# A change to a kernel

A Trainium2 kernel in raw Bass. Each change is traced through the code before it is run; then its result is given, and at the end why.

## The inputs

The reference program's inputs, by name, type and shape:

~~~text
x: float32 [2, 512, 128]
ctx_1024: float32 [2, 154, 128]
mask_BxSxS2_bk0: bool [2, 512, 154]
L0_xattn_Wq: float32 [128, 128]
L0_xattn_bq: float32 [128]
L0_xattn_Wk: float32 [128, 128]
L0_xattn_bk: float32 [128]
L0_xattn_Wv: float32 [128, 128]
L0_xattn_bv: float32 [128]
L0_xattn_Wo: float32 [128, 128]
L0_xattn_bo: float32 [128]
L0_ffn_gate_w: float32 [8, 128]
L0_ffn_ln_w: float32 [128]
L0_ffn_ln_b: float32 [128]
L0_ffn_fc1s: float32 [8, 512, 128]
L0_ffn_b1s: float32 [8, 512]
L0_ffn_fc2s: float32 [8, 128, 512]
L0_ffn_b2s: float32 [8, 128]
L1_xattn_W_attn: float32 [128, 256]
L1_ffn_Wr: float32 [128, 32]
L1_ffn_br: float32 [32]
L1_ffn_Wg_s: float32 [128, 64]
L1_ffn_bg_s: float32 [64]
L1_ffn_Wu_s: float32 [128, 64]
L1_ffn_bu_s: float32 [64]
L1_ffn_Wd_s: float32 [64, 128]
L1_ffn_bd_s: float32 [128]
L1_ffn_Wg: float32 [32, 128, 64]
L1_ffn_bg: float32 [32, 64]
L1_ffn_Wu: float32 [32, 128, 64]
L1_ffn_bu: float32 [32, 64]
L1_ffn_Wd: float32 [32, 64, 128]
L1_ffn_bd: float32 [32, 128]
~~~

## The kernel

This version passes the check below. Parts that the changes do not touch are left out, as marked.

~~~python
from contextlib import ExitStack
import numpy as np
import concourse.bass as bass
from concourse import mybir
P = 128
D = 128
B, S = 2, 512
T = B * S // P
TB = T // B
SK = 154
HEADS, DH = 16, 8
HH = HEADS // 2
FLAT = HH * SK
NBLK = -(-FLAT // P)
HW = HH * DH
COMBOS = 2 * B
E0, F0 = 8, 512
FT = F0 // P
CAP = B * S // E0
E1, I1, TOP = 32, 64, 8
PAIRS = E1 // 2 + 1
LOOPS = PAIRS // 3
GW = 3 * P + P
REC = GW + 2
EPS = 1e-5
ROUGH_AT = (1, 3, 6, 7)
SECOND_PICKS = {0: (0, 2), 1: (2, 5), 2: (5, T)}
VGROUPS = ((0, 4), (4, 8), (8, NBLK))
SHIFTS = [28, 24, 20, 16, 12, 8, 4, 0]
MASKED = -3.0e38
NOSLOT = 200.0
# ... lines 32 to 36 left out
ALU = mybir.AluOpType
ACT = mybir.ActivationFunctionType
AX = mybir.AxisListType
PACK = {}
# ... lines 41 to 46 left out
NPACK = _at
def build(nc, x_d, ctx2_d, ctxk_d, mask_d, watt_d, ind_d, pack_d, rows_d, gate_d, fc1_d, fc2_d, wout_d, wr_d, rec_d,
          bd_d, out_d):
    with ExitStack() as ctx:
        def sb(name, shape, dt=F32):
            return ctx.enter_context(nc.sbuf_tensor(name, shape, dt))
        def sem(name):
            return ctx.enter_context(nc.semaphore(name))
# ... lines 55 to 67 left out
        bank = ctx.enter_context(nc.psum_tensor("bank", [P, 8, 512], F32))
# ... lines 69 to 75 left out
        watt = sb("watt", [P, 6, D])
# ... lines 77 to 83 left out
        def const(name):
            return pack[:, PACK[name][0]:PACK[name][1]]
# ... lines 86 to 89 left out
        qa, qb, ka, kb = lay(arena_a, ([P, 2, S], [P, 2, S], [P, 2, NBLK * P], [P, 2, NBLK * P]))
# ... lines 91 to 97 left out
        vraw, vaug, pT = lay(arena_c, ([P, NBLK, D], [P, B, 2, NBLK, P], [P, 3, S]))
        ind = pT[HW:HW + HH, :, :].rearrange("p a b -> p (a b)")[:, 0:NBLK * P]
        ygT, hid, aff, ex, left, wsel, wT, wrow, slotT, sm = lay(arena_c, (
            [P, E0 * P], [P, 2, FT, P], [P, T, E1], [P, T, E1], [P, T, E1], [P, T, E1], [E1, T * P],
            [2 * E0, E0 * P], [E0, T * P // 2], [P, T, SK]))
# ... lines 103 to 118 left out
        xn = sb("xn", [P, T, D])
# ... lines 120 to 122 left out
        khi, klo = lay(arena_e, ([P, 2, B, SK], [P, 2, B, SK]))
        ohi, olo = lay(arena_e, ([P, E0, D], [P, E0, D]))
        smax = sb("smax", [P, COMBOS * TB, HH])
        osb = sb("osb", [P, S])
        att = sb("att", [P, S])
        attT = sb("attT", [P, S])
        x1 = sb("x1", [P, T, D])
# ... lines 130 to 159 left out
        bias = sb("bias", [P, 3, 2])
        def f32(ap):
            return ap.bitcast(F32)
        L = {n: sem("ld_" + n) for n in ("x0", "x1", "ctx2", "watt", "pack", "rows", "gate", "fc1", "fc2", "ctxa",
                                          "ctxb", "mask", "wout", "wr", "bd", "ind")}
        names = """var_ready rstd_ready consts_ready xn_ready xnT_psum xnT_ready q_psum qhi_ready qlo_ready k_psum
        kT_ready khi_ready klo_ready ka_first kb_ind expanded v_psum vraw_ready vaug_ready rough_done max_done
        mT_psum mT_ready score_psum exp_done pv_done o_psum osb_ready rsum_done att_ready attT_ready proj_psum xbo_ready
        pad_zero x1_ready y0_ready y0T_psum y0T_ready logit_psum lgsub_ready lgexp_ready sc_ready screp_ready srep_psum srep_ready
        count_ready ok_ready nok_psum delta_ready prefix_ready cand_ready thr_psum gteq_ready pre_psum slot_ready
        pick_ready yh_ready yhi_ready ylo_ready res_ready gath_psum ygT_ready wrow_psum wrow_ready w_psum w_ready
        esel_ready slotT_psum slotT_ready slotb_psum fc1_psum hid_ready schi_ready sclo_ready
        fc2_psum ohi_ready olo_ready pickT_ready scat_psum scT_ready back_psum x2_ready
        y2_ready y2T_psum y2T_ready s1_psum keep_ready sm_ready negmax_ready p1_ready p1n_ready p1T_psum p1T_ready
        co_psum co_ready o1_psum x3_ready y3_ready y3T_psum y3T_ready y3hi_ready y3lo_ready
        lr_psum aff0_ready ex_ready wsel_ready wT_psum wT_ready w3_ready w3ones_ready bdhi_ready bdlo_ready rec_ready0 rec_ready1 rec_ready2 split_ready
        bias_ready rec_asked split_begun gate_psum upw_psum sil_ready gu_ready hh_ready hhi_ready hlo_ready down_done y_psum yT_ready
        warm_done outT_psum out_ready stored dve_chain""".split()
        Z = {n: sem(n) for n in names}
        block = ctx.enter_context(nc.Block())
        @block.sync
        def _(sp):
            sp.dma_start(x[:, 0:TB], x_d[:, 0:TB]).then_inc(L["x0"], 16)
            sp.dma_start(watt[:, :, :], watt_d).then_inc(L["watt"], 16)
            sp.dma_start(x[:, TB:], x_d[:, TB:]).then_inc(L["x1"], 16)
            sp.dma_start(rows[:, :], rows_d).then_inc(L["rows"], 16)
            sp.dma_start(gate[:, :], gate_d).then_inc(L["gate"], 16)
            sp.dma_start(fc1[:, :, :], fc1_d).then_inc(L["fc1"], 16)
            sp.dma_start(fc2[:, :, :, :], fc2_d).then_inc(L["fc2"], 16)
            sp.dma_start(mask[:, :, :], mask_d).then_inc(L["mask"], 16)
            sp.dma_start(ctxa[:, :, :], ctxk_d[0:P]).then_inc(L["ctxa"], 16)
            sp.dma_start(ctxb[:, :, :], ctxk_d[P:SK]).then_inc(L["ctxb"], 16)
            sp.dma_start(wout[:, :, :], wout_d).then_inc(L["wout"], 16)
            sp.dma_start(wr[:, :], wr_d).then_inc(L["wr"], 16)
            sp.dma_start(bd[:, :], bd_d).then_inc(L["bd"], 16)
            for n in range(3):
                sp.dma_start(rec[:, n, :], rec_d[n]).then_inc(Z["rec_ready%d" % n], 16)
            with sp.Fori(1, LOOPS) as m:
                for u in range(3):
                    sp.wait_ge(Z["split_ready"], m * 3 + (u - 2))
                    sp.sem_inc(Z["rec_asked"], 1)
                    sp.dma_start(rec[:, u, :], rec_d[bass.ds(m * 3 + u, 1)].rearrange("o p c -> (o p) c"))\
                        .then_inc(Z["rec_ready%d" % u], 16)
            for n in range(3 * LOOPS, PAIRS):
                sp.wait_ge(Z["split_ready"], n - 2)
                sp.dma_start(rec[:, n % 3, :], rec_d[n]).then_inc(Z["rec_ready%d" % (n % 3)], 16)
            for b in range(B):
                sp.wait_ge(Z["out_ready"], b + 1)
                sp.dma_start(out_d[:, b * TB:(b + 1) * TB], out[:, b * TB:(b + 1) * TB]).then_inc(Z["stored"], 16)
            sp.wait_ge(Z["stored"], 16 * B)
        @block.gpsimd
        def _(pool):
            rstds = [0]
            def rsqrt():
                rstds[0] += 1
                pool.wait_ge(Z["var_ready"], rstds[0])
                h = (rstds[0] - 1) % 2
                pool.tensor_tensor(rstd[:, h], vareps[:, h], neghalf[:, :], ALU.pow).then_inc(Z["rstd_ready"], 1)
# ... lines 218 to 220 left out
            pool.memset(ka[:, :, FLAT:].bitcast(F32), 0.0).then_inc(Z["pad_zero"], 1)
            pool.memset(kb[:, :, FLAT:].bitcast(F32), 0.0).then_inc(Z["pad_zero"], 1)
            pool.wait_ge(Z["consts_ready"], 3)
            rsqrt()
            pool.wait_ge(Z["rstd_ready"], 1)
            pool.wait_ge(Z["pad_zero"], 2)
            expansions = [0]
            def expand(dst, src, c, rows):
                b, g = c // 2, c % 2
                expansions[0] += 1
                if expansions[0] > 1:
                    pool.wait_ge(Z["expanded"], expansions[0] - 1)
                pool.tensor_tensor(dst[0:rows, c % 2, 0:FLAT].rearrange("p (h k) -> p h k", h=HH),
                                   f32(src[0:rows, g, b, None, :]).broadcast_to([rows, HH, SK]),
                                   const("headmask")[0:rows, :, None].broadcast_to([rows, HH, SK]),
                                   ALU.mult).then_inc(Z["expanded"], 1)
            def values(b):
                pool.wait_ge(Z["vraw_ready"], 3 * (b + 1))
                for g in range(2):
                    v = vaug[:, b, g, :, :].rearrange("p i (a h d) -> p i a h d", a=2, h=HH)
                    pool.tensor_tensor(v[:, :, g], vraw[:, :, g * HW:(g + 1) * HW].rearrange("p i (h d) -> p i h d", h=HH),
                                       vm[:, :, :, None].broadcast_to([P, NBLK, HH, DH]), ALU.mult)\
                        .then_inc(Z["vaug_ready"], 1)
            vm = const("vmask").rearrange("p (i h) -> p i h", i=NBLK)
            pool.wait_ge(Z["klo_ready"], 1)
            expand(kb, klo, 0, HW)
            pool.wait_ge(Z["expanded"], 1)
            for b in range(B):
                for g in range(2):
                    v = vaug[:, b, g, :, :].rearrange("p i (a h d) -> p i a h d", a=2, h=HH)
                    pool.tensor_copy(v[:, :, 1 - g], vm[:, :, :, None].broadcast_to([P, NBLK, HH, DH]))\
                        .then_inc(Z["pad_zero"], 1)
                if b == 0:
                    values(0)
                    expand(ka, khi, 1, P)
                    expand(kb, klo, 1, HW)
                    rsqrt()
            for c in range(2, COMBOS):
                if c == 2:
                    pool.wait_ge(L["x0"], 16)
                    pool.wait_ge(L["x1"], 16)
                    pool.tensor_tensor(x1[:, :, :], x[:, :, :], const("bo")[:, None, :].broadcast_to([P, T, D]),
                                       ALU.add).then_inc(Z["xbo_ready"], 1)
                pool.wait_ge(Z["o_psum"], c - 1)
                expand(ka, khi, c, P)
# ... lines 266 to 269 left out
            rsqrt()
            rsqrt()
            rsqrt()
            rsqrt()
            pool.wait_ge(Z["y0_ready"], 2 * TB)
            pool.tensor_tensor(res[:, :, :], x1[:, :, :], y0[:, :, :], ALU.add).then_inc(Z["res_ready"], 1)
            pool.memset(sm[:, :, :], MASKED).then_inc(Z["pad_zero"], 1)
            pool.wait_ge(Z["yhi_ready"], 1)
            pool.tensor_tensor(ylo[:, :, :], xn[:, :, :], f32(yhi[:, :, :]), ALU.subtract).then_inc(Z["ylo_ready"], 1)
            pool.wait_ge(Z["schi_ready"], 1)
            pool.tensor_tensor(schl[:, :, E0:], sc[:, :, :], f32(schl[:, :, 0:E0]), ALU.subtract)\
                .then_inc(Z["sclo_ready"], 1)
            pool.wait_ge(Z["gath_psum"], 2)
# ... lines 283 to 291 left out
            def split(u):
                pool.tensor_copy(whi[:, u, :], rec[:, u, 0:GW])\
                    .then_inc(Z["bias_ready"], 1)
                pool.tensor_copy(bias[:, u, :], rec[:, u, GW:REC]).then_inc(Z["bias_ready"], 1)
            def split_lo(u):
                pool.tensor_tensor(wlo[:, u, :], rec[:, u, 0:3 * P], f32(whi[:, u, 0:3 * P]), ALU.subtract)\
                    .then_inc(Z["split_ready"], 1)
# ... lines 299 to 320 left out
        def _(dve):
            chain = [0]
            def link(ins):
                chain[0] += 1
                ins.then_inc(Z["dve_chain"], 1)
                dve.wait_ge(Z["dve_chain"], chain[0])
            norms = [0]
            def measure(src, t0):
                h = norms[0] % 2
                norms[0] += 1
                for i in range(TB):
                    ins = dve.bn_stats(stats[:, h, i, :], src[:, t0 + i, :])
                link(ins)
                for i in range(TB):
                    ins = dve.bn_aggr(mv[:, h, i, :], stats[:, h, i, :])
                link(ins)
                dve.tensor_scalar_add(vareps[:, h], mv[:, h, :, 1], EPS).then_inc(Z["var_ready"], 1)
                return norms[0]
            def center(n, src, dst, t0, done):
                h = (n - 1) % 2
                dve.wait_ge(Z["rstd_ready"], n)
                for i in range(TB):
                    dve.tensor_scalar(dst[:, t0 + i, :], src[:, t0 + i, :], mv[:, h, i, 0:1], rstd[:, h, i:i + 1],
                                      ALU.subtract, ALU.mult).then_inc(Z[done], 1)
            def norm(src, dst, t0, done):
                center(measure(src, t0), src, dst, t0, done)
# ... lines 347 to 349 left out
            dve.wait_ge(Z["kT_ready"], 2)
            dve.tensor_copy(khi[:, :, :, :], kT[:, :, :, :]).then_inc(Z["khi_ready"], 1)
            dve.wait_ge(Z["khi_ready"], 1)
            dve.tensor_tensor(klo[:, :, :, :], kT[:, :, :, :], f32(khi[:, :, :, :]), ALU.subtract)\
# ... lines 354 to 358 left out
            def q_lo(c):
                dve.wait_ge(Z["qhi_ready"], 2 * c + 2)
                dve.scalar_tensor_tensor(qa[HW:P, c % 2, :], bank[HW:P, 6, :], const("bq")[HW:P, c % 2:c % 2 + 1],
                                         f32(qa[HW:P, c % 2, :]), ALU.add, ALU.subtract)\
                    .then_inc(Z["qlo_ready"], 1)
            def maxima(c, i):
                n = c * TB + i
                c0 = 3 * 512 * (i % 2) if c == 0 else 0
                dve.wait_ge(Z["rough_done"], n + 1)
                dve.tensor_reduce(smax[:, n, :], flat[:, c0:c0 + FLAT].rearrange("p (h k) -> p h k", h=HH), AX.X, ALU.max)\
                    .then_inc(Z["max_done"], 1)
            def normalise(c):
                g = c % 2
                own, other = slice(g * HW, (g + 1) * HW), slice((1 - g) * HW, (2 - g) * HW)
                dve.wait_ge(Z["osb_ready"], c + 1)
                if c >= 2:
                    dve.wait_ge(Z["attT_ready"], 1)
                dve.reciprocal(att[own, :], osb[other, :]).then_inc(Z["rsum_done"], 1)
                dve.wait_ge(Z["rsum_done"], c + 1)
                dve.tensor_tensor(att[own, :], osb[own, :], att[own, :], ALU.mult).then_inc(Z["att_ready"], 1)
            def residual(b):
                dve.wait_ge(Z["proj_psum"], b + 1)
                dve.wait_ge(Z["xbo_ready"], 1)
                v = x1[:, b * TB:(b + 1) * TB, :].rearrange("p t d -> p (t d)")
                dve.tensor_tensor(v, bank[:, 7, :], v, ALU.add).then_inc(Z["x1_ready"], 1)
            q_lo(0)
            for i in range(TB):
                maxima(0, i)
            dve.wait_ge(L["x1"], 16)
            norm(x, xn, TB, "xn_ready")
            dve.tensor_copy(trib[:, :], const("tri")).then_inc(Z["consts_ready"], 1)
            dve.tensor_copy(groupb[:, :], const("group")).then_inc(Z["consts_ready"], 1)
            def logit_bank(b):
                return bank[:, (2, 6)[b], 0:TB * E0].rearrange("p (t e) -> p t e", t=TB)
            def gate_shift(b):
                ts = slice(b * TB, (b + 1) * TB)
                dve.wait_ge(Z["logit_psum"], b + 1)
                link(dve.tensor_reduce(small[:, 0, ts], logit_bank(b), AX.X, ALU.max))
                dve.tensor_tensor(lg[:, ts], logit_bank(b), small[:, 0, ts, None].broadcast_to([P, TB, E0]), ALU.subtract)\
                    .then_inc(Z["lgsub_ready"], 1)
            def gate_scores(b):
                ts = slice(b * TB, (b + 1) * TB)
                dve.wait_ge(Z["lgexp_ready"], b + 1)
                link(dve.tensor_reduce(small[:, 1, ts], lg[:, ts], AX.X, ALU.add))
                link(dve.reciprocal(small[:, 2, ts], small[:, 1, ts]))
                dve.tensor_tensor(sc[:, ts], lg[:, ts], small[:, 2, ts, None].broadcast_to([P, TB, E0]), ALU.mult)\
                    .then_inc(Z["sc_ready"], 1)
                dve.wait_ge(Z["sc_ready"], b + 1)
                dve.tensor_copy(screp[:, ts], sc[:, ts, :, None].broadcast_to([P, TB, E0, P // E0]))\
                    .then_inc(Z["screp_ready"], 1)
            for c in range(COMBOS):
                if c + 1 < COMBOS:
                    q_lo(c + 1)
                    for i in range(TB):
                        if c and i == 1:
                            normalise(c - 1)
                        maxima(c + 1, i)
                    if c == 2:
                        residual(0)
            normalise(2)
            dve.wait_ge(Z["x1_ready"], 1)
            norm(x1, y0, 0, "y0_ready")
            dve.wait_ge(Z["y0_ready"], TB)
            norm(y0, xn, 0, "yh_ready")
            gate_shift(0)
            dve.wait_ge(L["mask"], 16)
            dve.tensor_scalar(keep[:, :, :], mask[:, :, :], 0.0, None, ALU.is_equal).then_inc(Z["keep_ready"], 1)
            gate_scores(0)
            normalise(COMBOS - 1)
            residual(1)
            dve.wait_ge(Z["x1_ready"], 2)
            norm(x1, y0, TB, "y0_ready")
            dve.wait_ge(Z["y0_ready"], T)
            n = measure(y0, TB)
            gate_shift(1)
            center(n, y0, xn, TB, "yh_ready")
            gate_scores(1)
            dve.memset(prefix[:, :], 0).then_inc(Z["prefix_ready"], 1)
            dve.wait_ge(Z["prefix_ready"], 1)
            dve.wait_ge(Z["srep_ready"], 2)
            for k, shift in enumerate(SHIFTS):
                c = const("cand0") if k == 0 else cand[:, :].bitcast(F32)
                if k:
# ... lines 442 to 451 left out
                else:
                    dve.tensor_scalar(delta[:, 0:1], nok, -1.0, None, ALU.add).then_inc(Z["delta_ready"], 1)
                dve.tensor_scalar(delta[:, 1:2], nok, -1.0, float(1 << shift), ALU.add, ALU.mult)\
                    .then_inc(Z["delta_ready"], 1)
# ... lines 456 to 479 left out
            def picks(g, t):
                n = E0 // 2
                for e in range(g * n, (g + 1) * n):
                    ins = dve.tensor_scalar(pick[:, t, e, :], const("iota"), slot[:, t, e:e + 1], None, ALU.is_equal)
                ins.then_inc(Z["pick_ready"], 1)
            def picks_turned(e):
                for b in range(B):
                    if b and e >= 2:
                        low_out(e - 2)
                    dve.wait_ge(Z["slotb_psum"], 2 * e + b + 1)
                    dve.tensor_scalar(pickT[:, e, b * S:(b + 1) * S], bank[:, 5, :], const("row"), None, ALU.is_equal)\
                        .then_inc(Z["pickT_ready"], 1)
            def slot_scores(g):
                dve.wait_ge(Z["w_psum"], g + 1)
                n = E0 // 2
                dve.tensor_copy(wslot[:, g * n:(g + 1) * n], bank[:, 1, 0:n]).then_inc(Z["w_ready"], 1)
            def low_out(e):
                dve.wait_ge(Z["ohi_ready"], e + 1)
                dve.scalar_tensor_tensor(olo[:, e, :], bank[:, 4, 0:D], wslot[:, e:e + 1], f32(ohi[:, e, :]),
                                         ALU.mult, ALU.subtract).then_inc(Z["olo_ready"], 1)
            for t in range(T):
                picks(0, t)
# ... lines 502 to 512 left out
            for b in range(B):
                dve.wait_ge(Z["back_psum"], b + 1)
                dve.tensor_tensor(half(x2, b), bank[:, b, :], half(res, b), ALU.add).then_inc(Z["x2_ready"], 1)
                dve.wait_ge(Z["x2_ready"], b + 1)
                n.append(measure(x2, b * TB))
            for b in range(B):
                center(n[b], x2, xn, b * TB, "y2_ready")
            dve.wait_ge(Z["keep_ready"], 1)
            dve.wait_ge(Z["pad_zero"], 2)
            for b in range(B):
                t0 = b * TB
                dve.wait_ge(Z["s1_psum"], b + 1)
                dve.copy_predicated(sm[:, t0:t0 + 3, :], keep[:, t0:t0 + 3, :],
                                    bank[:, 2 + 2 * b, 0:3 * SK].rearrange("p (t k) -> p t k", t=3))
                link(dve.copy_predicated(sm[:, t0 + 3, :], keep[:, t0 + 3, :], bank[:, 3 + 2 * b, 0:SK]))
# ... lines 528 to 539 left out
            for b in range(B):
                dve.wait_ge(Z["o1_psum"], b + 1)
                dve.tensor_tensor(half(x3, b), bank[:, 2 + 2 * b, :], half(x2, b), ALU.add).then_inc(Z["x3_ready"], 1)
                dve.wait_ge(Z["x3_ready"], b + 1)
                n.append(measure(x3, b * TB))
# ... lines 545 to 576 left out
            def hidden(k, c, u, first=False):
                dve.wait_ge(Z["sil_ready"], k + 1)
                dve.wait_ge(Z["upw_psum"], k + 1)
                dve.scalar_tensor_tensor(gu[:, c, :], bank[:, 2 + c, :], bias[:, u, 1:2], sil[:, c, :],
                                         ALU.add, ALU.mult).then_inc(Z["gu_ready"], 1)
                if not first:
                    low_hidden(k - 1, 1 - c)
                dve.wait_ge(Z["gu_ready"], k + 1)
                dve.tensor_tensor(hh[:, c, :], gu[:, c, :], bank[:, 4 + c, :], ALU.mult).then_inc(Z["hh_ready"], 1)
            def low_hidden(k, c):
                dve.wait_ge(Z["hhi_ready"], k + 1)
                dve.tensor_tensor(hlo[:, c, :], hh[:, c, :], f32(hhi[:, c, :]), ALU.subtract)\
                    .then_inc(Z["hlo_ready"], 1)
# ... lines 590 to 604 left out
        def _(act):
# ... lines 606 to 609 left out
            for g in range(2):
                act.wait_ge(Z["k_psum"], g + 1)
                act.activation(kT[:, g, :, :].rearrange("p b k -> p (b k)"), bank[:, 3 + g, 0:B * SK], ACT.Identity,
                               bias=const("bk")[:, g:g + 1]).then_inc(Z["kT_ready"], 1)
            def turned(b):
                act.wait_ge(Z["xnT_psum"], b + 1)
                act.copy(xnT[:, b * S:(b + 1) * S], bank[:, 6, :]).then_inc(Z["xnT_ready"], 1)
            def queries(c):
                act.wait_ge(Z["q_psum"], c + 1)
                bq = const("bq")[:, c % 2:c % 2 + 1]
                act.activation(qa[:, c % 2, :], bank[:, 6, :], ACT.Identity, bias=bq).then_inc(Z["qhi_ready"], 1)
                act.activation(qb[0:HW, c % 2, :], bank[0:HW, 6, :], ACT.Identity, bias=bq[0:HW])\
                    .then_inc(Z["qhi_ready"], 1)
            def values(b, r):
                if b and r == 0:
                    act.wait_ge(Z["vaug_ready"], 2 * b)
                i0, i1 = VGROUPS[r]
                act.wait_ge(Z["v_psum"], 3 * b + r + 1)
                act.copy(vraw[:, i0:i1, :].rearrange("p i d -> p (i d)"), bank[:, 6, 0:(i1 - i0) * P])\
                    .then_inc(Z["vraw_ready"], 1)
            def minus_max(c):
                act.wait_ge(Z["mT_psum"], c + 1)
                act.mul(qb[HW:HW + HH, c % 2, :], bank[0:HH, 7, :], -1.0).then_inc(Z["mT_ready"], 1)
            def with_bias(b):
                act.wait_ge(Z["att_ready"], 2 * (b + 1))
                act.activation(attT[:, :], att[:, :], ACT.Identity, bias=const("bv")).then_inc(Z["attT_ready"], 1)
            def outputs(c):
                act.wait_ge(Z["o_psum"], c + 1)
                if c:
                    act.wait_ge(Z["att_ready"], c)
                act.copy(osb[:, :], bank[:, 5, :]).then_inc(Z["osb_ready"], 1)
            def gate_input(b):
                act.wait_ge(Z["y0T_psum"], b + 1)
                act.copy(xnT[:, b * S:(b + 1) * S], bank[:, b, :]).then_inc(Z["y0T_ready"], 1)
            def gate_exp(b):
                act.wait_ge(Z["lgsub_ready"], b + 1)
                v = lg[:, b * TB:(b + 1) * TB, :]
                act.activation(v, v, ACT.Exp).then_inc(Z["lgexp_ready"], 1)
            def gate_rows(b):
                act.wait_ge(Z["srep_psum"], b + 1)
                act.copy(srep[:, b * S:(b + 1) * S], bank[:, 3 + b, :]).then_inc(Z["srep_ready"], 1)
            turned(0)
            queries(0)
            act.wait_ge(L["ind"], 16)
            act.wait_ge(Z["pad_zero"], 2)
            for n in range(2):
                act.copy(kb[HW:HW + HH, n, :], ind).then_inc(Z["kb_ind"], 1)
            for r in range(3):
                values(0, r)
            minus_max(0)
            for c in range(COMBOS):
                for i in range(NBLK):
                    n = c * NBLK + i
                    act.wait_ge(Z["score_psum"], n + 1)
                    if n >= 3:
                        act.wait_ge(*((Z["o_psum"], (n - 2) // NBLK) if (n - 2) % NBLK == 0 else
                                      (Z["pv_done"], n - 2 - (n - 3) // NBLK)))
                    elif n == 0:
# ... lines 668 to 670 left out
                    if c and i == 0:
                        outputs(c - 1)
                    if c + 1 < COMBOS and i == 0:
                        queries(c + 1)
                    if c == 3 and i == 7:
                        gate_input(0)
                    if c == 0 and i == 4:
                        turned(1)
                    if c == 1 and i in (2, 4, 6):
                        values(1, i // 2 - 1)
                    if c == 2 and i == 5:
                        with_bias(0)
                    if c + 1 < COMBOS and i == 8:
                        minus_max(c + 1)
            gate_exp(0)
            outputs(COMBOS - 1)
            gate_rows(0)
            with_bias(1)
            gate_input(1)
            gate_exp(1)
            gate_rows(1)
            act.wait_ge(Z["yh_ready"], T)
            act.copy(yhi[:, :, :], xn[:, :, :]).then_inc(Z["yhi_ready"], 1)
            act.wait_ge(Z["sc_ready"], 2)
            act.copy(schl[:, :, 0:E0], sc[:, :, :]).then_inc(Z["schi_ready"], 1)
            act.copy(esel[:, :].rearrange("p (e j) -> p e j", e=E0), ident[0:E0, 0:E0, None].broadcast_to([E0, E0, P]))\
                .then_inc(Z["esel_ready"], 1)
            act.activation(warm[:, :], neghalf[:, 0:1], ACT.Gelu_apprx_tanh).then_inc(Z["warm_done"], 1)
            for b in range(B):
                act.wait_ge(Z["slotT_psum"], b + 1)
                act.copy(slotT[:, b * S:(b + 1) * S], bank[0:E0, 6 + b, :]).then_inc(Z["slotT_ready"], 1)
            def gathered(g):
                cs = slice(g * S, (g + 1) * S)
                act.wait_ge(Z["gath_psum"], g + 1)
                act.activation(ygT[:, cs], bank[:, 0, :], ACT.Identity, bias=const("ln_b"), scale=const("ln_w"))\
                    .then_inc(Z["ygT_ready"], 1)
                act.wait_ge(Z["wrow_psum"], g + 1)
                act.copy(wrow[:, cs], bank[0:2 * E0, 1, :]).then_inc(Z["wrow_ready"], 1)
            def high_out(e):
                act.wait_ge(Z["fc2_psum"], e + 1)
                act.wait_ge(Z["w_ready"], 1 + 2 * e // E0)
                act.activation(ohi[:, e, :], bank[:, 4, 0:D], ACT.Copy, scale=wslot[:, e:e + 1])\
                    .then_inc(Z["ohi_ready"], 1)
# ... lines 714 to 750 left out
            def silu(k, c, u):
                act.wait_ge(Z["gate_psum"], k + 1)
                act.activation(sil[:, c, :], bank[:, c, :], ACT.Silu, bias=bias[:, u, 0:1]).then_inc(Z["sil_ready"], 1)
            def high_hidden(k, c, free=True):
                act.wait_ge(Z["hh_ready"], k + 1)
                if free:
                    act.wait_ge(Z["down_done"], k - 1)
                act.copy(hhi[:, c, :], hh[:, c, :]).then_inc(Z["hhi_ready"], 1)
            def act_step(k, c, u, free=True):
                act.wait_ge(Z["hh_ready"], k - 1)
                silu(k, c, u)
                high_hidden(k - 1, 1 - c, free)
# ... lines 763 to 782 left out
        def _(pe):
            def turn(dst, src, n=P):
                return pe.transpose(dst, src, ident[0:n, 0:n])
            free6 = [None]
            def take6(sem_, count):
                if free6[0]:
                    pe.wait_ge(*free6[0])
                free6[0] = (sem_, count)
# ... lines 791 to 796 left out
            def turned(b):
                take6(Z["xnT_ready"], b + 1)
                pe.wait_ge(Z["xn_ready"], TB * (b + 1))
                for i in range(TB):
                    ins = turn(bank[:, 6, i * P:(i + 1) * P], xn[:, b * TB + i, :])
                ins.then_inc(Z["xnT_psum"], 1)
            def queries(c):
                b, g = c // 2, c % 2
                take6(Z["qlo_ready"], c + 1)
                pe.wait_ge(Z["xnT_ready"], b + 1)
                pe.matmul(bank[:, 6, :], watt[:, g, :], xnT[:, b * S:(b + 1) * S], start=True, stop=True)\
                    .then_inc(Z["q_psum"], 1)
            def values(b, r):
                take6(Z["vraw_ready"], 3 * b + r + 1)
                i0, i1 = VGROUPS[r]
                for i in range(i0, i1):
                    o = (P * i) % SK
                    ins = pe.matmul(bank[:, 6, (i - i0) * D:(i - i0 + 1) * D], ctx2[:, b, o:o + P], watt[:, 4, :],
                                    start=True, stop=True)
                ins.then_inc(Z["v_psum"], 1)
            chunks = ((0, 512), (512, 1024), (1024, FLAT))
            def rough(c, i):
                n = c * TB + i
                c0 = 0
                if c:
                    pe.wait_ge(Z["max_done"], n)
                else:
                    c0 = 3 * 512 * (i % 2)
                    if i >= 2:
                        pe.wait_ge(Z["max_done"], i - 1)
                if i == 0:
                    pe.wait_ge(Z["qlo_ready"], c + 1)
                    if c:
                        pe.wait_ge(Z["expanded"], 2 * c)
                    else:
                        pe.wait_ge(Z["ka_first"], 1)
                for k0, k1 in chunks:
                    ins = pe.matmul(flat[:, c0 + k0:c0 + k1], qa[:, c % 2, i * P:(i + 1) * P], ka[:, c % 2, k0:k1],
                                    start=True, stop=True)
                ins.then_inc(Z["rough_done"], 1)
            def maxima(c):
                pe.wait_ge(Z["max_done"], TB * (c + 1))
                if c:
                    pe.wait_ge(Z["mT_ready"], c)
                if c == 3:
                    pe.wait_ge(Z["x1_ready"], 1)
                for i in range(TB):
                    ins = turn(bank[0:HH, 7, i * P:(i + 1) * P], smax[:, c * TB + i, :])
                ins.then_inc(Z["mT_psum"], 1)
            def scores(c, i):
# ... lines 847 to 849 left out
                if i == 0:
                    pe.wait_ge(Z["qhi_ready"], 2 * c + 2)
                    pe.wait_ge(Z["mT_ready"], c + 1)
                    pe.wait_ge(Z["expanded"], 2 * c + 1)
                    if c == 0:
                        pe.wait_ge(Z["kb_ind"], 2)
                        pe.wait_ge(Z["pad_zero"], 2)
                cols = slice(i * P, (i + 1) * P)
                pe.matmul(bank[:, 3 + n % 2, :], ka[:, c % 2, cols], qa[:, c % 2, :], start=True, stop=False)
                pe.matmul(bank[:, 3 + n % 2, :], kb[0:HW + HH, c % 2, cols], qb[0:HW + HH, c % 2, :],
                          start=False, stop=True).then_inc(Z["score_psum"], 1)
            def attend(c, i):
                b, g, n = c // 2, c % 2, c * NBLK + i
                if i == 0:
                    pe.wait_ge(Z["vaug_ready"], 2 * (b + 1))
                    pe.wait_ge(Z["pad_zero"], 2 + 2 * (b + 1))
                    if c:
                        pe.wait_ge(Z["osb_ready"], c)
                pe.wait_ge(Z["exp_done"], n + 1)
                ins = pe.matmul(bank[:, 5, :], vaug[:, b, g, i, :], pT[:, n % 3, :], start=(i == 0),
                                stop=(i == NBLK - 1))
                ins.then_inc(Z["o_psum"] if i == NBLK - 1 else Z["pv_done"], 1)
            def project(b):
                pe.wait_ge(Z["attT_ready"], b + 1)
                pe.wait_ge(Z["mT_ready"], 3 if b == 0 else 4)
                for i in range(TB):
                    ins = pe.matmul(bank[:, 7, i * P:(i + 1) * P], attT[:, i * P:(i + 1) * P], watt[:, 5, :],
                                    start=True, stop=True)
                ins.then_inc(Z["proj_psum"], 1)
            def gate_turn(b):
                pe.wait_ge(Z["y0_ready"], TB * (b + 1))
                for i in range(TB):
                    ins = turn(bank[:, b, i * P:(i + 1) * P], y0[:, b * TB + i, :])
                ins.then_inc(Z["y0T_psum"], 1)
            def logits(b):
                pe.wait_ge(L["gate"], 16)
                pe.wait_ge(Z["y0T_ready"], b + 1)
                for i in range(TB):
                    t = b * TB + i
                    ins = pe.matmul(bank[:, (2, 6)[b], i * E0:(i + 1) * E0], xnT[:, t * P:(t + 1) * P], gate[:, :],
                                    start=True, stop=True)
                ins.then_inc(Z["logit_psum"], 1)
            def score_rows(b):
                pe.wait_ge(Z["screp_ready"], b + 1)
                for i in range(TB):
                    ins = turn(bank[:, 3 + b, i * P:(i + 1) * P], screp[:, b * TB + i].rearrange("p e j -> p (e j)"))
                ins.then_inc(Z["srep_psum"], 1)
            turned(0)
            queries(0)
# ... lines 899 to 904 left out
            for c in range(COMBOS):
                for i in range(NBLK):
                    if c * NBLK + i + 1 < COMBOS * NBLK:
                        scores(c + (i + 1) // NBLK, (i + 1) % NBLK)
                    if c + 1 < COMBOS:
                        if i == 0:
                            queries(c + 1)
                        if i in ROUGH_AT:
                            rough(c + 1, ROUGH_AT.index(i))
                    if c == 0 and i == 4:
                        turned(1)
                    if c == 1 and i in (2, 4, 6):
                        values(1, i // 2 - 1)
                    if c == 2 and i == 7:
                        project(0)
                    if c == 3 and i == 6:
# ... lines 921 to 926 left out
            score_rows(0)
            project(1)
            gate_turn(1)
            logits(1)
            score_rows(1)
            pe.wait_ge(Z["consts_ready"], 5)
            pe.wait_ge(Z["x1_ready"], 2)
            for k in range(len(SHIFTS)):
                pe.wait_ge(Z["ok_ready"], k + 1)
                if k:
                    pe.wait_ge(Z["delta_ready"], 2 * k)
                pe.matmul(bank[:, 7, 0:1], groupb[:, :], okb[:, :], start=True, stop=True).then_inc(Z["nok_psum"], 1)
            pe.wait_ge(Z["prefix_ready"], len(SHIFTS) + 1)
            turn(bank[:, 6, 0:P], prefix[:, :].bitcast(F32).broadcast_to([P, P])).then_inc(Z["thr_psum"], 1)
            pe.wait_ge(Z["gteq_ready"], 2)
            pv = bank[:, 6, 0:2 * T * E0].rearrange("p (k t e) -> p k t e", k=2, t=T)
# ... lines 943 to 977 left out
            def slot_scores(g):
                n = E0 // 2
                pe.wait_ge(Z["wrow_ready"], g + 1)
                for j in range(n):
                    e = g * n + j
                    ins = pe.matmul(bank[:, 1, j:j + 1], wrow[:, e * P:(e + 1) * P],
                                    const("esel")[0:2 * E0, e:e + 1], start=True, stop=True)
                ins.then_inc(Z["w_psum"], 1)
            def slots_of(e, b):
                pe.wait_ge(Z["slotT_ready"], b + 1)
                pe.wait_ge(Z["esel_ready"], 1)
                if e or b:
                    pe.wait_ge(Z["pickT_ready"], 2 * e + b)
                pe.matmul(bank[:, 5, :], esel[:, e * P:(e + 1) * P], slotT[:, b * S:(b + 1) * S],
                          start=True, stop=True).then_inc(Z["slotb_psum"], 1)
            def first_layer(e):
                pe.wait_ge(Z["ygT_ready"], 1 + 2 * e // E0)
                if e >= 2:
                    pe.wait_ge(Z["hid_ready"], FT * (e - 1))
                for f in range(FT):
                    ins = pe.matmul(bank[:, 2 + e % 2, f * P:(f + 1) * P], fc1[:, e, f * P:(f + 1) * P],
                                    ygT[:, e * P:(e + 1) * P], start=True, stop=True)
                ins.then_inc(Z["fc1_psum"], 1)
            def second_layer(e):
                pe.wait_ge(Z["hid_ready"], FT * (e + 1))
                if e:
                    pe.wait_ge(Z["olo_ready"], e)
                pe.matmul(bank[:, 4, 0:D], onesrow[:, :], rows[0:1, e * D:(e + 1) * D], start=True, stop=False)
                for f in range(FT):
                    ins = pe.matmul(bank[:, 4, 0:D], hid[:, e % 2, f, :], fc2[:, e, f, :], start=False,
                                    stop=(f == FT - 1))
                ins.then_inc(Z["fc2_psum"], 1)
            def scatter(e):
                pe.wait_ge(Z["olo_ready"], e + 1)
                pe.wait_ge(Z["pickT_ready"], 2 * (e + 1))
                for b in range(B):
                    cs = slice(b * S, (b + 1) * S)
                    pe.matmul(bank[:, 6 + b, :], ohi[:, e, :], pickT[:, e, cs], start=(e == 0), stop=False)
                    ins = pe.matmul(bank[:, 6 + b, :], olo[:, e, :], pickT[:, e, cs], start=False, stop=(e == E0 - 1))
                    if e == E0 - 1:
                        ins.then_inc(Z["scat_psum"], 1)
# ... lines 1019 to 1082 left out
            def gate_and_up(c, u):
                cs = slice(c * S, (c + 1) * S)
                for j in range(2):
                    w = slice(j * P, (j + 1) * P)
                    d = bank[:, 2 * j + c, :]
                    pe.matmul(d, whi[:, u, w], y3hi[:, cs], start=True, stop=False)
                    pe.matmul(d, whi[:, u, w], y3lo[:, cs], start=False, stop=False)
                    ins = pe.matmul(d, wlo[:, u, w], y3hi[:, cs], start=False, stop=True)
                    if j == 0:
                        ins.then_inc(Z["gate_psum"], 1)
            def router_weights(c, u):
                pe.matmul(bank[:, 4 + c, :], whi[0:3 * E1, u, 3 * P:GW], w3[:, c * S:(c + 1) * S],
                          start=True, stop=True).then_inc(Z["upw_psum"], 1)
# ... lines 1096 to 1113 left out
            def down(k, c, u, last=False):
                pe.wait_ge(Z["hhi_ready"], k + 1)
                w = slice(2 * P, 3 * P)
                d = bank[:, 6 + c, :]
                pe.matmul(d, whi[:, u, w], hhi[:, c, :], start=False, stop=False, skip_group_check=True)
                pe.matmul(d, wlo[:, u, w], hhi[:, c, :], start=False, stop=False, skip_group_check=True)
                pe.wait_ge(Z["hlo_ready"], k + 1)
                ins = pe.matmul(d, whi[:, u, w], hlo[:, c, :], start=False, stop=last, skip_group_check=True)
                ins.then_inc(Z["y_psum"] if last else Z["down_done"], 1)
# ... lines 1123 to 1172 left out
def kernel(**inputs):
# ... lines 1174 to 1221 left out
    args = [nc.dram_tensor(k, v.shape, mybir.dt.from_np(v.dtype), kind="ExternalInput").ap()
            for k, v in arrays.items()]
    out = nc.dram_tensor("out_0", (P, T, D), F32, kind="ExternalOutput").ap()
# ... lines 1225 to 1228 left out
~~~

## The check

Each version is built for the chip and then run in the instruction-level simulator with its race detector on. The run must end, and the outputs must be finite and agree with the reference within bounds. A version can fail by a data race, a semaphore race, a deadlock, NaN or inf, wrong values, a read of memory that it has not written, or a refusal by the build. The simulator fills memory that was never written with NaN and refuses most reads of bytes that still belong to an earlier tile.

## Change 1, to the kernel above

~~~diff
--- before.py
+++ after.py
@@ -165,7 +165,7 @@
         names = """var_ready rstd_ready consts_ready xn_ready xnT_psum xnT_ready q_psum qhi_ready qlo_ready k_psum
         kT_ready khi_ready klo_ready ka_first kb_ind expanded v_psum vraw_ready vaug_ready rough_done max_done
         mT_psum mT_ready score_psum exp_done pv_done o_psum osb_ready rsum_done att_ready attT_ready proj_psum xbo_ready
-        pad_zero x1_ready y0_ready y0T_psum y0T_ready logit_psum lgsub_ready lgexp_ready sc_ready screp_ready srep_psum srep_ready
+        pad_zero ones_ready sm_filled x1_ready y0_ready y0T_psum y0T_ready logit_psum lgsub_ready lgexp_ready sc_ready screp_ready srep_psum srep_ready
         count_ready ok_ready nok_psum delta_ready prefix_ready cand_ready thr_psum gteq_ready pre_psum slot_ready
         pick_ready yh_ready yhi_ready ylo_ready res_ready gath_psum ygT_ready wrow_psum wrow_ready w_psum w_ready
         esel_ready slotT_psum slotT_ready slotb_psum fc1_psum hid_ready schi_ready sclo_ready
@@ -177,6 +177,10 @@
         warm_done outT_psum out_ready stored dve_chain""".split()
         Z = {n: sem(n) for n in names}
         block = ctx.enter_context(nc.Block())
+        def indicators(copy, b, g):
+            v = vaug[:, b, g, :, :].rearrange("p i (a h d) -> p i a h d", a=2, h=HH)
+            mask_ = const("vmask").rearrange("p (i h) -> p i h", i=NBLK)
+            copy(v[:, :, 1 - g], mask_[:, :, :, None].broadcast_to([P, NBLK, HH, DH])).then_inc(Z["ones_ready"], 1)
         @block.sync
         def _(sp):
             sp.dma_start(x[:, 0:TB], x_d[:, 0:TB]).then_inc(L["x0"], 16)
@@ -244,17 +248,13 @@
             vm = const("vmask").rearrange("p (i h) -> p i h", i=NBLK)
             pool.wait_ge(Z["klo_ready"], 1)
             expand(kb, klo, 0, HW)
-            pool.wait_ge(Z["expanded"], 1)
-            for b in range(B):
-                for g in range(2):
-                    v = vaug[:, b, g, :, :].rearrange("p i (a h d) -> p i a h d", a=2, h=HH)
-                    pool.tensor_copy(v[:, :, 1 - g], vm[:, :, :, None].broadcast_to([P, NBLK, HH, DH]))\
-                        .then_inc(Z["pad_zero"], 1)
-                if b == 0:
-                    values(0)
-                    expand(ka, khi, 1, P)
-                    expand(kb, klo, 1, HW)
-                    rsqrt()
+            expand(ka, khi, 1, P)
+            expand(kb, klo, 1, HW)
+            pool.wait_ge(Z["expanded"], 3)
+            values(0)
+            rsqrt()
+            for g in range(2):
+                indicators(pool.tensor_copy, 1, g)
             for c in range(2, COMBOS):
                 if c == 2:
                     pool.wait_ge(L["x0"], 16)
@@ -273,7 +273,7 @@
             rsqrt()
             pool.wait_ge(Z["y0_ready"], 2 * TB)
             pool.tensor_tensor(res[:, :, :], x1[:, :, :], y0[:, :, :], ALU.add).then_inc(Z["res_ready"], 1)
-            pool.memset(sm[:, :, :], MASKED).then_inc(Z["pad_zero"], 1)
+            pool.memset(sm[:, :, :], MASKED).then_inc(Z["sm_filled"], 1)
             pool.wait_ge(Z["yhi_ready"], 1)
             pool.tensor_tensor(ylo[:, :, :], xn[:, :, :], f32(yhi[:, :, :]), ALU.subtract).then_inc(Z["ylo_ready"], 1)
             pool.wait_ge(Z["schi_ready"], 1)
@@ -367,25 +367,24 @@
                 dve.wait_ge(Z["rough_done"], n + 1)
                 dve.tensor_reduce(smax[:, n, :], flat[:, c0:c0 + FLAT].rearrange("p (h k) -> p h k", h=HH), AX.X, ALU.max)\
                     .then_inc(Z["max_done"], 1)
-            def normalise(c):
+            def normalise(c, c0=0, c1=S):
                 g = c % 2
                 own, other = slice(g * HW, (g + 1) * HW), slice((1 - g) * HW, (2 - g) * HW)
                 dve.wait_ge(Z["osb_ready"], c + 1)
                 if c >= 2:
                     dve.wait_ge(Z["attT_ready"], 1)
-                dve.reciprocal(att[own, :], osb[other, :]).then_inc(Z["rsum_done"], 1)
-                dve.wait_ge(Z["rsum_done"], c + 1)
-                dve.tensor_tensor(att[own, :], osb[own, :], att[own, :], ALU.mult).then_inc(Z["att_ready"], 1)
-            def residual(b):
-                dve.wait_ge(Z["proj_psum"], b + 1)
+                dve.reciprocal(att[own, c0:c1], osb[other, c0:c1]).then_inc(Z["rsum_done"], 1)
+                dve.wait_ge(Z["rsum_done"], c + 1 + (c0 > 0))
+                dve.tensor_tensor(att[own, c0:c1], osb[own, c0:c1], att[own, c0:c1], ALU.mult)\
+                    .then_inc(Z["att_ready"], 1)
+            def residual(b, c0=0, c1=S):
+                dve.wait_ge(Z["proj_psum"], b + 1 + (c0 > 0))
                 dve.wait_ge(Z["xbo_ready"], 1)
-                v = x1[:, b * TB:(b + 1) * TB, :].rearrange("p t d -> p (t d)")
-                dve.tensor_tensor(v, bank[:, 7, :], v, ALU.add).then_inc(Z["x1_ready"], 1)
+                v = x1[:, b * TB:(b + 1) * TB, :].rearrange("p t d -> p (t d)")[:, c0:c1]
+                dve.tensor_tensor(v, bank[:, 5 if c0 else 7, c0:c1], v, ALU.add).then_inc(Z["x1_ready"], 1)
             q_lo(0)
             for i in range(TB):
                 maxima(0, i)
-            dve.wait_ge(L["x1"], 16)
-            norm(x, xn, TB, "xn_ready")
             dve.tensor_copy(trib[:, :], const("tri")).then_inc(Z["consts_ready"], 1)
             dve.tensor_copy(groupb[:, :], const("group")).then_inc(Z["consts_ready"], 1)
             def logit_bank(b):
@@ -413,6 +412,9 @@
                         if c and i == 1:
                             normalise(c - 1)
                         maxima(c + 1, i)
+                        if c == 0 and i == 1:
+                            dve.wait_ge(L["x1"], 16)
+                            norm(x, xn, TB, "xn_ready")
                     if c == 2:
                         residual(0)
             normalise(2)
@@ -424,15 +426,17 @@
             dve.wait_ge(L["mask"], 16)
             dve.tensor_scalar(keep[:, :, :], mask[:, :, :], 0.0, None, ALU.is_equal).then_inc(Z["keep_ready"], 1)
             gate_scores(0)
-            normalise(COMBOS - 1)
-            residual(1)
-            dve.wait_ge(Z["x1_ready"], 2)
+            for c0, c1 in ((0, S // 2), (S // 2, S)):
+                normalise(COMBOS - 1, c0, c1)
+            for c0, c1 in ((0, S // 2), (S // 2, S)):
+                residual(1, c0, c1)
+            dve.wait_ge(Z["x1_ready"], 3)
             norm(x1, y0, TB, "y0_ready")
             dve.wait_ge(Z["y0_ready"], T)
             n = measure(y0, TB)
             gate_shift(1)
+            gate_scores(1)
             center(n, y0, xn, TB, "yh_ready")
-            gate_scores(1)
             dve.memset(prefix[:, :], 0).then_inc(Z["prefix_ready"], 1)
             dve.wait_ge(Z["prefix_ready"], 1)
             dve.wait_ge(Z["srep_ready"], 2)
@@ -518,7 +522,7 @@
             for b in range(B):
                 center(n[b], x2, xn, b * TB, "y2_ready")
             dve.wait_ge(Z["keep_ready"], 1)
-            dve.wait_ge(Z["pad_zero"], 2)
+            dve.wait_ge(Z["sm_filled"], 1)
             for b in range(B):
                 t0 = b * TB
                 dve.wait_ge(Z["s1_psum"], b + 1)
@@ -630,9 +634,10 @@
             def minus_max(c):
                 act.wait_ge(Z["mT_psum"], c + 1)
                 act.mul(qb[HW:HW + HH, c % 2, :], bank[0:HH, 7, :], -1.0).then_inc(Z["mT_ready"], 1)
-            def with_bias(b):
-                act.wait_ge(Z["att_ready"], 2 * (b + 1))
-                act.activation(attT[:, :], att[:, :], ACT.Identity, bias=const("bv")).then_inc(Z["attT_ready"], 1)
+            def with_bias(b, c0=0, c1=S):
+                act.wait_ge(Z["att_ready"], 2 * (b + 1) + (c0 > 0))
+                act.activation(attT[:, c0:c1], att[:, c0:c1], ACT.Identity, bias=const("bv"))\
+                    .then_inc(Z["attT_ready"], 1)
             def outputs(c):
                 act.wait_ge(Z["o_psum"], c + 1)
                 if c:
@@ -654,6 +659,8 @@
             act.wait_ge(Z["pad_zero"], 2)
             for n in range(2):
                 act.copy(kb[HW:HW + HH, n, :], ind).then_inc(Z["kb_ind"], 1)
+            for g in range(2):
+                indicators(act.copy, 0, g)
             for r in range(3):
                 values(0, r)
             minus_max(0)
@@ -674,7 +681,7 @@
                         queries(c + 1)
                     if c == 3 and i == 7:
                         gate_input(0)
-                    if c == 0 and i == 4:
+                    if c == 0 and i == 8:
                         turned(1)
                     if c == 1 and i in (2, 4, 6):
                         values(1, i // 2 - 1)
@@ -685,7 +692,8 @@
             gate_exp(0)
             outputs(COMBOS - 1)
             gate_rows(0)
-            with_bias(1)
+            for c0, c1 in ((0, S // 2), (S // 2, S)):
+                with_bias(1, c0, c1)
             gate_input(1)
             gate_exp(1)
             gate_rows(1)
@@ -862,7 +870,7 @@
                 b, g, n = c // 2, c % 2, c * NBLK + i
                 if i == 0:
                     pe.wait_ge(Z["vaug_ready"], 2 * (b + 1))
-                    pe.wait_ge(Z["pad_zero"], 2 + 2 * (b + 1))
+                    pe.wait_ge(Z["ones_ready"], 2 * (b + 1))
                     if c:
                         pe.wait_ge(Z["osb_ready"], c)
                 pe.wait_ge(Z["exp_done"], n + 1)
@@ -870,12 +878,14 @@
                                 stop=(i == NBLK - 1))
                 ins.then_inc(Z["o_psum"] if i == NBLK - 1 else Z["pv_done"], 1)
             def project(b):
-                pe.wait_ge(Z["attT_ready"], b + 1)
-                pe.wait_ge(Z["mT_ready"], 3 if b == 0 else 4)
-                for i in range(TB):
-                    ins = pe.matmul(bank[:, 7, i * P:(i + 1) * P], attT[:, i * P:(i + 1) * P], watt[:, 5, :],
-                                    start=True, stop=True)
-                ins.then_inc(Z["proj_psum"], 1)
+                pe.wait_ge(Z["mT_ready"], 3 + b)
+                for i in range(TB):
+                    half = b and i >= TB // 2
+                    pe.wait_ge(Z["attT_ready"], b + 1 + half)
+                    ins = pe.matmul(bank[:, 5 if half else 7, i * P:(i + 1) * P], attT[:, i * P:(i + 1) * P],
+                                    watt[:, 5, :], start=True, stop=True)
+                    if i == TB - 1 or (b and i == TB // 2 - 1):
+                        ins.then_inc(Z["proj_psum"], 1)
             def gate_turn(b):
                 pe.wait_ge(Z["y0_ready"], TB * (b + 1))
                 for i in range(TB):
@@ -911,7 +921,7 @@
                             queries(c + 1)
                         if i in ROUGH_AT:
                             rough(c + 1, ROUGH_AT.index(i))
-                    if c == 0 and i == 4:
+                    if c == 0 and i == 8:
                         turned(1)
                     if c == 1 and i in (2, 4, 6):
                         values(1, i // 2 - 1)
@@ -930,7 +940,7 @@
             logits(1)
             score_rows(1)
             pe.wait_ge(Z["consts_ready"], 5)
-            pe.wait_ge(Z["x1_ready"], 2)
+            pe.wait_ge(Z["x1_ready"], 3)
             for k in range(len(SHIFTS)):
                 pe.wait_ge(Z["ok_ready"], k + 1)
                 if k:
~~~

### Trace

1. Hunks, in order.
 - Names: `ones_ready` and `sm_filled` added.
 - New helper `indicators(copy, b, g)`: writes `vaug[:, b, g]`, half `1 - g`, from `vmask`.
 - Pool: expansions 2 and 3 move before `values(0)`, then a rsqrt, then indicators for b=1.
 - `sm` memset: increments `sm_filled`.
 - `normalise` and `residual`: gain column ranges; `residual` may read bank 5.
 - DVE: the second norm of `x` moves into c=0, i=1. The last normalise/residual split in halves. `gate_scores(1)` goes before `center`. The `sm` wait is renamed.
 - ACT: `with_bias` gains columns, indicators for b=0 are added, `turned(1)` moves to i=8, and `with_bias(1)` runs in halves.
 - PE: `attend` waits on `ones_ready`, `project` uses banks 7 and 5, `turned(1)` moves to i=8, and the `x1_ready` wait becomes 3.

2. Semaphore budget. Sixteen loads plus roughly 140 names plus two stays below the 256 on the core, of which some are reserved.

3. Helper operands. NBLK = ceil(1232/128) = 10. `v[:, :, 1 - g]` is [128,10,8,8], and the broadcast `vmask` has the same shape. ACT already copies a broadcast source into `esel`, and ACT may write SBUF. ACT's first pack wait is in omitted lines, but ACT reads `const("bk")` and `const("bq")` before this point, so the pack is loaded by then.

4. Can different increments meet the `ones_ready` wait? PE waits for 2 at b=0 and 4 at b=1. ACT gives two and Pool gives two. If Pool's two could arrive first, the b=0 wait would pass without ACT's data. Pool issues `values(0)` before its indicators, and that begins with `pool.wait_ge(Z["vraw_ready"], 3 * (b + 1))`, i.e. 3. The three increments come from ACT copies issued after both ACT indicators. The Trainium skill states the ScalarE queue is strict FIFO, and increments fire on completion. So ACT's two precede Pool's two, and value 2 means exactly b=0. At b=1 all four are needed.

5. `vaug` writers at b=0. ACT writes half `1 - g` and Pool writes half `g`, which are disjoint columns, and the same `vraw_ready` wait orders Pool after ACT. At b=1 both writers are Pool on disjoint columns. PE waits for both `vaug_ready` and `ones_ready`. `vraw`, `vaug` and `pT` come out of one `lay` call, as separate entries of one layout, so ACT's write does not touch `ind` in `pT`.

6. `pad_zero` now reaches only 2. Printed waits: Pool 2, ACT 2, PE `scores` 2. `attend`'s former 4 and 6 are replaced, and so is the DVE wait before `sm`. The new DVE wait `sm_filled` 1 is met by the one memset, which precedes it on Pool after y0_ready 8, and nothing in front of it needs `s1`.

7. Pool expansions. kb c=0 is number 1, ka c=1 is 2 (waits 1), kb c=1 is 3 (waits 2), then the explicit wait for 3. At c=2 number 4 waits 3. PE `rough(1,0)` needs `expanded` 2 and `scores(1,0)` needs 3, both now available no later than before. ACT's `kb` rows 64–71 are disjoint from Pool's rows 0–63. khi and klo are final after `klo_ready`.

8. Does moving the second norm deadlock?
 - DVE at c=0: q_lo(1), maxima(1,0) (rough_done 5, PE i=1), maxima(1,1) (rough_done 6, PE i=3), then `measure` gives var_ready 2 and `center` waits rstd_ready 2.
 - Pool's second rsqrt follows `values(0)`, which needs only vraw_ready 3. ACT and PE produce that from the b=0 context groups, and ACT does so before its main loop.
 - PE at i=6 needs max_done 6, already given by maxima(1,1). At i=7 it needs max_done 7, from maxima(1,2) after the norm. PE's `turned(1)` at i=8 needs xn_ready 8, given by that norm.
 - No edge leads from Pool's rsqrt back to PE i=7, so this is a chain and not a cycle.

9. `turned(1)` at i=8. `take6` first waits for the previous bank 6 user, queries(1), through qlo_ready 2. The next user, `queries(2)` at c=1, i=0, waits xnT_ready 2. ACT reaches i=8 with pv_done 6 (n=8: 6 - 5//10 = 6), from attends 0–5, issued earlier. It then waits xnT_psum 2 before minus_max(1). The PE `maxima` site is omitted, but it waits on max_done and mT_ready 1, not on xnT_ready, so either order holds. `values(1,0)` at c=1, i=2 comes later on both engines.

10. trib/groupb copies come earlier. `consts_ready` 4 and 5 still follow the first norm, which needs Pool to have passed its wait for 3. Their storage is in omitted lines.

11. Split normalise, c=3. `rsum_done` waits are 4 then 5, with `att_ready` 4 then 5. `with_bias(1)` waits 2*2+0 = 4 and 5. `outputs(3)` waits 3, which normalise(2) gives. The first half reads att[:, 0:256]: rows 0–63 from normalise(2), rows 64–127 from the first half. DVE's later write covers columns 256–511 only.

12. attT reuse. ACT overwrites attT after att_ready 4. DVE reached that after residual(0), which waited proj_psum 1, so project(0) has finished reading.

13. `project`. b=0: `half` is 0, waits attT_ready 1, mT_ready 3, one increment at i=3. b=1: i=0,1 wait 2 and write bank 7 columns 0–255, incrementing at i=1 (value 2). i=2,3 wait 1+1+True = 3 and write bank 5 columns 256–511, incrementing at i=3 (value 3). DVE waits 2 for bank 7 `[0:256]` and 3 for bank 5 `[256:512]`. The columns match.

14. Is bank 5 free, and is there a collision? attT_ready 3 follows att_ready 5, which follows osb_ready 4, so ACT's copy of bank 5 is complete. While DVE reads bank 7, PE writes bank 5: different banks, which the skill on PSUM allows. Afterwards PE touches banks 1, 6 and 4, then `pe.wait_ge(Z["x1_ready"], 3)` stands before bank 7 is reused and before `slots_of` writes bank 5. Both DVE reads are closed there.

15. `x1_ready`. 1 from residual(0), then 2 and 3. DVE waits 1 and later 3, PE waits 1 at maxima(3) and 3 later. No printed wait is left at 2.

16. `gate_scores(1)` before `center`. It waits lgexp_ready 2. ACT gets there by gate_input(1) (y0T_psum 2) and gate_exp(1) (lgsub_ready 2 from gate_shift(1)). None needs yh_ready, since ACT's `yh_ready` T wait follows gate_rows(1). `gate_scores` writes `small`, `sc` and `screp`, not `mv` or `rstd`, so `center` keeps its operands with n=6, h=1. Pool's sixth rsqrt needs only var_ready 6.

17. Weighing. No printed line yields a race, a short count or a cycle. Omitted lines (arena layouts, and any unprinted wait on `x1_ready`, `proj_psum` or `pad_zero`) are not guessed at. The riskiest new access is the two-engine `ones_ready` with PE's wait for 2, closed by Pool's wait for vraw_ready 3 in `values(0)`. Next is bank 5 in `project(1)`, closed by attT_ready 3 and x1_ready 3. The forecast is that this version passes.

Verdict before the run: it passes the check (chance of passing: 83 in 100).

### Result

The version passed the check.

## Why change 1 passed

A near version failed with a data race:

~~~text
PsumBankConflict: PSUM bank conflict (core 0): PE WRITE(bank) and the earlier DVE READ(bank) both use PSUM bank 7, partitions 0-31, and nothing orders them: the earlier instruction is DVE instruction #96 and engine PE is only synchronized with DVE instructions through #95.
Prior Instruction I-422 : DVE TensorTensor wait:S[xbo_ready]>=1 out=[dt.float32@x1_set+512:[[1024, 128], [1, 256]]] in=[dt.float32@bank_set+3584:[[4096, 128], [1, 256]], dt.float32@x1_set+512:[[1024, 128], [1, 256]]] op=AluOpType.add  update:S[x1_ready]++1
[cut]
~~~

From that version to this one:

~~~diff
--- before.py
+++ after.py
@@ -253,7 +253,7 @@
             pool.wait_ge(Z["expanded"], 3)
             values(0)
+            rsqrt()
             for g in range(2):
                 indicators(pool.tensor_copy, 1, g)
-            rsqrt()
             for c in range(2, COMBOS):
                 if c == 2:
@@ -382,5 +382,5 @@
                 dve.wait_ge(Z["xbo_ready"], 1)
                 v = x1[:, b * TB:(b + 1) * TB, :].rearrange("p t d -> p (t d)")[:, c0:c1]
-                dve.tensor_tensor(v, bank[:, 7, c0:c1], v, ALU.add).then_inc(Z["x1_ready"], 1)
+                dve.tensor_tensor(v, bank[:, 5 if c0 else 7, c0:c1], v, ALU.add).then_inc(Z["x1_ready"], 1)
             q_lo(0)
             for i in range(TB):
@@ -682,5 +682,5 @@
                     if c == 3 and i == 7:
                         gate_input(0)
-                    if c == 0 and i == 4:
+                    if c == 0 and i == 8:
                         turned(1)
                     if c == 1 and i in (2, 4, 6):
@@ -883,6 +883,6 @@
                     half = b and i >= TB // 2
                     pe.wait_ge(Z["attT_ready"], b + 1 + half)
-                    ins = pe.matmul(bank[:, 7, i * P:(i + 1) * P], attT[:, i * P:(i + 1) * P], watt[:, 5, :],
-                                    start=True, stop=True)
+                    ins = pe.matmul(bank[:, 5 if half else 7, i * P:(i + 1) * P], attT[:, i * P:(i + 1) * P],
+                                    watt[:, 5, :], start=True, stop=True)
                     if i == TB - 1 or (b and i == TB // 2 - 1):
                         ins.then_inc(Z["proj_psum"], 1)
@@ -922,5 +922,5 @@
                         if i in ROUGH_AT:
                             rough(c + 1, ROUGH_AT.index(i))
-                    if c == 0 and i == 4:
+                    if c == 0 and i == 8:
                         turned(1)
                     if c == 1 and i in (2, 4, 6):
~~~

The easiest place to break is the split of `project(1)` and `residual(1)`. PE may start the second half once `attT_ready` is 3. That follows DVE's second `normalise` multiply, but not DVE's first residual, which comes next in DVE's program. So PE can write the second half while DVE reads bank 7, columns 0 to 255.

`bank[:, 5 if half else 7, i * P:(i + 1) * P]` puts the second half in another bank, and `bank[:, 5 if c0 else 7, c0:c1]` reads it there. Bank 5 is free: `attT_ready` 3 rests on `att_ready` 5, hence on `osb_ready` 4, ACT's finished copy. `pe.wait_ge(Z["x1_ready"], 3)` then holds PE's next writes to bank 7 and bank 5 until both residuals are done.

The near version kept both halves in bank 7. Its message names the DVE add reading `bank_set+3584` (7 × 512, 256 columns) and writing `x1_set+512`: the first half of `residual(1)`. PE is synchronized only through #95, likely the second `normalise` multiply, and the read is #96. The PE instruction is cut; it is likely the i = 2 matmul. If so, the columns are disjoint, and the deciding rule is the bank conflict, stated by the message and by the Trainium skill's PSUM page: guard by bank × quadrant, not address. Before the split, both of `project`'s waits stood ahead of all four matmuls and `x1_ready` 2 held back later PE writes.

On a chip. No chip run of this version is shown, and a pass in the simulator leaves that open.

The trace in hindsight. Step 14 decided it: "While DVE reads bank 7, PE writes bank 5", with steps 13 and 15 fixing the counts 2 and 3. Step 17 ranked `ones_ready` above bank 5; the near version shows that the split of `project(1)` and `residual(1)`, with both halves in bank 7, was the place that had failed, and bank 5 is its repair. Step 4's argument for `ones_ready` stands on printed lines and the pass agrees with it. Steps 3, 9 and 10 leaned partly on left-out lines: ACT's first pack wait, PE's `maxima` site, the storage of `trib` and `groupb`. The pass leaves no fault showing there in the simulator. The moved norm in step 8 also ran to the end, so the chain it traced is no deadlock.

To carry over. When a PSUM producer and its consumer are split into halves so that they overlap, check whether the second half's write is ordered after the first half's read or goes to another bank, since disjoint columns of one bank still conflict. Then check that the borrowed bank's last reader and next writer are both covered by a wait.
